# A change to a kernel

A Trainium2 kernel in raw Bass. Each change is traced through the code before it is run; then its result is given, and at the end why.

## The inputs

From the reference program:

~~~python
kernel_name = 'mk_conv_preact_d2_conv_nchw128_r2_985831'
~~~

The reference program's inputs, by name, type and shape:

~~~text
x: float32 [16, 64, 64, 64]
L0_conv_w_in: float32 [128, 64]
L0_conv_b_in: float32 [128]
L0_conv_kg_w1: float32 [128, 128]
L0_conv_kg_b1: float32 [128]
L0_conv_kg_w2: float32 [1152, 128]
L0_conv_kg_b2: float32 [1152]
L0_conv_w_out: float32 [64, 128]
L0_conv_b_out: float32 [64]
L1_conv_w_off: float32 [18, 64, 3, 3]
L1_conv_b_off: float32 [18]
L1_conv_w_mask: float32 [9, 64, 3, 3]
L1_conv_b_mask: float32 [9]
L1_conv_w_def: float32 [64, 64, 3, 3]
L1_conv_w_1x1: float32 [64, 91, 1, 1]
L1_conv_b_1x1: float32 [64]
L1_conv_bn_gamma: float32 [64]
L1_conv_bn_beta: float32 [64]
L1_conv_bn_mean: float32 [64]
L1_conv_bn_var: float32 [64]
~~~

## The kernel

This version passes the check below. Parts that the changes do not touch are left out, as marked.

~~~python
from contextlib import ExitStack
import concourse.bass as bass
from concourse import mybir
F32 = mybir.dt.float32
I32 = mybir.dt.int32
ALU = mybir.AluOpType
ACT = mybir.ActivationFunctionType
B, C, H, W = 16, 64, 64, 64
HID = 2 * C
PIX = H * W
KK = 9
CH = 512
NCH = PIX // CH
ROWS = CH // W
TILES = CH // 128
NT = PIX // 128
PW = W + 2
TR = H + 1
REC = 2 * C
# ... lines 20 to 24 left out
KERNEL_STEPS = 7 + PE_TAPS
PAIRS = KK // 2
GROUPS = PAIRS + 1
COPIES = GROUPS + 1
# ... lines 29 to 34 stand in the diff
    ((1, "last_row"), (1, "to_table 0"), (2, "offsets 0"), (3, "to_table 1"), (3, "offsets 1"),
     (4, "to_table 2"), (5, "to_pixels 0"), (5, "to_table 3"), (6, "offsets 2"),
     (7, "offsets 3"), (8, "to_table 4"), (8, "finish"), (KK, "to_pixels 1")),
    ((1, "offsets 4"), (2, "offsets 5"), (2, "to_table 5"), (3, "to_pixels 2"), (4, "offsets 6"), (4, "to_table 6"),
     (5, "offsets 7"), (6, "to_table 7"), (7, "to_pixels 3"), (8, "finish")),
    ((1, "points 0"), (2, "points 1"), (2, "next_indices"), (3, "points 2"), (4, "hidden 0"), (5, "hidden 1"),
     (6, "hidden 2"), (7, "hidden 3"), (8, "finish")),
# ... lines 42 to 44 left out
def group(b, g, plan, sample, steps):
    done = 0
    for units, step in plan:
        if units > done:
            sample(b, g, done, units)
            done = units
        name, _, number = step.partition(" ")
        if name in steps:
            steps[name](b, g, int(number or 0))
    if done < KK:
        sample(b, g, done, KK)
GN_STEPS = 7
MEAN, VAR, POOL, UNITS, KERN = 400, 401, 402, 403, 404
MATH_STEPS = 17
IDX_STEP = 11
# ... lines 60 to 65 stand in the diff
    x = ins["x"].rearrange("b c h w -> b c (h w)")
    y = out.rearrange("b c h w -> b c (h w)")
    with ExitStack() as ctx:
        def sb(name, shape, dt=F32):
            return ctx.enter_context(nc.sbuf_tensor(name, shape, dt))
        def ps(name):
            return ctx.enter_context(nc.psum_tensor(name, [128, CH], F32))
        def sem(name):
            return ctx.enter_context(nc.semaphore(name))
        ident = sb("ident", [128, 128])
# ... lines 76 to 84 left out
        w_last = sb("w_last", [C + OM, C])
        vec = sb("vec", [128, 8])
        b_1x1 = sb("b_1x1", [C, 1])
# ... lines 88 to 93 stand in the diff
        bn_scale = sb("bn_scale", [C, 1])
        bn_shift = sb("bn_shift", [C, 1])
        bn_tmp = sb("bn_tmp", [C, 1])
# ... lines 97 to 103 left out
        xb = sb("xb", [128, 2, PIX])
# ... lines 105 to 113 left out
        gmean1 = sb("gmean1", [128, 1])
        nmean1 = sb("nmean1", [128, 1])
        rinv1 = sb("rinv1", [128, 1])
# ... lines 117 to 119 left out
        np1 = sb("np1", [128, PW, PW])
        np_runs = np1[:, :, :].rearrange("p r x -> p (r x)")
# ... lines 122 to 130 left out
        idx = sb("idx", [128, 2 * NCH, KK, TILES], I32)
        wgt = sb("wgt", [128, 2 * NCH, KK, TILES, 4])
        w_def = wgt[:, :, :, :, :].rearrange("p g k t d -> p (g k t d)")[0:C, 0:KK * C]
        ixu = sb("ixu", [128, 2, KK, TILES], I32)
        gat = sb("gat", [128, KK, TILES * 2 * REC])
        pairs = sb("pairs", [128, PAIRS, TILES, 2 * C])
        single = sb("single", [128, TILES // 2, 2 * C])
# ... lines 138 to 143 stand in the diff
        yo_ps = ps("yo_ps")
        tr_ps = ps("tr_ps")
        om_ps = ps("om_ps")
        wgt_ps = ps("wgt_ps")
        rstd1 = wgt_ps[:, CH - 1:CH]
        conv_ps = [(tr_ps, om_ps), (z_ps, wgt_ps)]
        weights_in, late_in, x_first = sem("weights_in"), sem("late_in"), sem("x_first")
        cleared, consts_set = sem("cleared"), sem("consts_set")
        border_out = sem("border_out")
        set_chain = sem("set_chain")
        set_dve, set_pe, set_act = sem("set_dve"), sem("set_pe"), sem("set_act")
        x_in = [sem("x_in_lower"), sem("x_in_upper")]
        x_stat_done, kernel_dve, kernel_pe, kernel_act = sem("x_stat_done"), sem("kernel_dve"), sem("kernel_pe"), sem("kernel_act")
        n0_done, xh_mm, xh_done = sem("n0_done"), sem("xh_mm"), sem("xh_done")
        conv, taps_mm = sem("conv"), sem("taps_mm")
        clip, mished = sem("clip"), sem("mished")
# ... lines 160 to 167 stand in the diff
        px_mm, px_done = sem("px_mm"), sem("px_done")
        math, first_math = sem("math"), sem("first_math")
        ixu_done = sem("ixu_done")
        gathered = [sem(f"gathered{k}") for k in range(KK)]
        wgt_done = sem("wgt_done")
        scaled, summed, tap_mm, tap_done, z_mm = sem("scaled"), sem("summed"), sem("tap_mm"), sem("tap_done"), sem("z_mm")
        zs_done, oc_done, oc_out = sem("zs_done"), sem("oc_done"), sem("oc_out")
        WEIGHTS = {
            "pair2": pair2[:, :], "vec": vec[:, :], "w_in": w_in[:, :], "kg_w1": kg_w1[:, :], "kg_w2": kg_w2[:, :, :],
            "kg_b2": kg_b2[:, :], "ident": ident[:, :],
# ... lines 178 to 197 left out
        def _(sp):
            sp.sem_inc(rec_out[0], 16)
            sp.sem_inc(rec_out[1], 16)
            sp.sem_inc(last_out, 16)
            sp.sem_inc(oc_out, 16)
            def load_x(n, h):
                if not is_first(n):
                    sp.wait_ge(x_in[h], n * 16)
                sp.dma_start(xb[C * h:C * h + C, n % 2, :], x[n, :, :] if isinstance(n, int) else x[bass.ds(n, 1), :, :].rearrange("o c p -> (o c) p")).then_inc(x_in[h], 16)
            def store_last(n):
                sp.wait_ge(last_rec, n + 1)
                dst = table_rows[bass.ds((n % 2) * (TR * PW) + PIX, 2 * LAST), :].rearrange("(t p) d -> p t d", p=LAST)
                sp.dma_start(dst, rec_l[:, :].rearrange("p (t d) -> p t d", t=2)).then_inc(last_out, 16)
            def store_chunks(n, s):
                for j in range(2):
                    c = s * 2 + j
# ... lines 214 to 219 stand in the diff
                sp.dma_start(dst, oc[:, :]).then_inc(oc_out, 16)
            sp.dma_start(xb[C:, 0, 0:PIX // 2], x[0, :, 0:PIX // 2]).then_inc(x_first, 16)
            sp.dma_start(xb[C:, 0, PIX // 2:], x[0, :, PIX // 2:]).then_inc(x_in[1], 16)
            for name, tile in WEIGHTS.items():
                sp.dma_start(tile, ins[name]).then_inc(weights_in, 16)
            for name, tile in LATE.items():
                sp.dma_start(tile, ins[name]).then_inc(late_in, 16)
            load_x(0, 0)
            sp.wait_ge(cleared, 2)
            zero_runs = table_rows[TR * PW:, :].rearrange("(a p n) d -> a p (n d)", a=2, p=65)
            zeros = np_runs[0:65, 0:zero_runs.shape[2]]
            for a in range(2):
# ... lines 232 to 240 stand in the diff
                    load_x(b + 2, 1)
                for g in range(0, 4):
                    store_out(b, g)
                if more:
                    store_last(b + 1)
                    store_chunks(b + 1, 0)
                    store_chunks(b + 1, 1)
                store_out(b, 4)
                if more:
                    store_chunks(b + 1, 2)
                    store_chunks(b + 1, 3)
# ... lines 252 to 260 left out
            sp.wait_ge(oc_out, 16 * (B * NCH + 1))
            sp.wait_ge(rec_out[0], B * REC_SLOT + 16)
            sp.wait_ge(rec_out[1], B * REC_SLOT + 16)
            sp.wait_ge(last_out, 16 * (B + 1))
            sp.wait_ge(border_out, 32)
        @block.gpsimd
        def _(pool):
            pool.memset(xh[:, :, :], 0.0).then_inc(cleared, 1)
            pool.memset(np1[:, :, :], 0.0).then_inc(cleared, 1)
            pool.wait_ge(border_out, 32)
            def image(b):
                pool.wait_ge(rec_out[0], b * REC_SLOT + (REC_SLOT + 16))
                pool.wait_ge(rec_out[1], b * REC_SLOT + (REC_SLOT + 16))
                pool.wait_ge(last_out, b * 16 + 32)
                for two in range(0, NCH // 2):
                    for i in range(2):
                        q = b * NCH + two * 2 + i
                        pool.wait_ge(ixu_done, q + 1)
                        for k in range(KK):
                            if k in THROTTLE:
                                pool.wait_ge(tap_mm, q * GROUPS + THROTTLE[k])
                            for t in range(TILES):
                                pool.indirect_dma_start(gat[:, k, t * 2 * REC:(t + 1) * 2 * REC], None, table_rows,
                                                        bass.IndirectOffsetOnAxis(ixu[:, i, k, t:t + 1], 0)).then_inc(gathered[k], 16)
# ... lines 285 to 287 left out
        def _(pe):
            pe.sem_inc(xh_mm, 2)
            pe.sem_inc(yo_mm, 2)
            pe.sem_inc(tr_mm, 2)
            pe.sem_inc(px_mm, 2)
            pe.sem_inc(tap_mm, GROUPS)
            pe.sem_inc(z_mm, 2)
# ... lines 295 to 314 left out
            def banks_free(n):
                pe.wait_ge(x1_done, n * NCH + 1)
                pe.wait_ge(rec_done, n * NCH + 1)
                pe.wait_ge(px_done, n * NCH + 1)
            def hidden(n, s):
                if s == 0 and n == 1:
                    pe.wait_ge(set_dve, 1)
                elif s == 0 and n > 1:
                    banks_free(n)
                for j in range(2):
                    q = n * NCH + s * 2 + j
                    pe.wait_ge(n0_done, q + 2)
                    pe.wait_ge(xh_done, q + 1)
                    pe.matmul(hidden_ps(n, j)[:, :], w_in[C:, :], n0[C:, j, :], start=True, stop=True).then_inc(xh_mm, 1)
            def taps(n, s, j, buf=0):
# ... lines 330 to 337 left out
            def project(n, s, buf=0):
                for j in range(2):
                    q = n * NCH + s * 2 + j
# ... lines 341 to 346 stand in the diff
                pe.matmul(xh_ps[:, 0:1], pair2[:, :], aggr1[:, 0:1], start=True, stop=True).then_inc(gn_pe, 1)
            def group_var(n):
                pe.wait_ge(gn_dve, n * GN_STEPS + 4)
                pe.matmul(xh_ps[:, 1:2], pair2[:, :], sq1[:, :], start=True, stop=True).then_inc(gn_pe, 1)
            def last_row(n):
                pe.wait_ge(np_done, n * 2 + 2)
                for t in range(2):
                    m = pe.transpose(xh_ps[0:LAST, (t + 1) * REC:(t + 2) * REC], np_runs[:, PIX + t * LAST:PIX + (t + 1) * LAST], ident[:, :])
                m.then_inc(last_mm, 1)
            def to_table(n, c, kernels_of=None):
                q = n * NCH + c
                if c == 0 and kernels_of is not None:
                    pe.wait_ge(kernel_dve, kernels_of * KERNEL_STEPS + 7)
                if c == 0:
                    pe.wait_ge(np_done, n * 2 + 2)
                pe.wait_ge(rec_done, q + 1)
# ... lines 363 to 368 stand in the diff
                                  start=(i == 0), stop=(i == 5))
                if hi == 6:
                    m.then_inc(om_mm, 1)
            def to_pixels(n, s):
                pe.wait_ge(om_done, n * NCH + s * 2 + 2)
                for t in range(2 * TILES):
                    m = pe.transpose(xh_ps[:, t * OM:(t + 1) * OM], omc[:, t // TILES, t % TILES * 128:(t % TILES + 1) * 128], ident[0:OM, 0:OM])
                m.then_inc(px_mm, 2)
            def first_pixels(n, c):
                if c == 0:
                    pe.wait_ge(last_rec, n + 1)
                pe.wait_ge(om_done, n * NCH + c + 1)
                pe.wait_ge(px_done, n * NCH + c + 1)
                for t in range(TILES):
                    m = pe.transpose(xh_ps[:, t * OM:(t + 1) * OM], omc[:, c % 2, t * 128:(t + 1) * 128], ident[0:OM, 0:OM])
                m.then_inc(px_mm, 1)
# ... lines 385 to 389 left out
            def product(b, g, p):
                q = b * NCH + g
                pe.wait_ge(tap_done, q * COPIES + (p + 3 if p < PAIRS else COPIES + 2))
                if p < PAIRS:
                    pe.matmul(z_ps[0:C, :], w_pair[:, p, :], val[:, p % 2, :], start=(p == 0), stop=False).then_inc(z_mm, 1)
                else:
                    pe.matmul(z_ps[0:C, :], w_last[:, :], cat[0:C + OM, b % 2, span(g)], start=False, stop=True).then_inc(z_mm, 1)
            def sample(b, g, lo=0, hi=KK):
# ... lines 398 to 423 left out
            for s in range(NCH // 2):
                for j in range(2):
                    taps(0, s, j, s % 2)
                if s > 0:
                    project(0, s - 1, (s - 1) % 2)
# ... lines 429 to 433 left out
            project(0, NCH // 2 - 1, 1)
            x_var(1)
            x_norm(1)
# ... lines 437 to 469 stand in the diff
                    steps["x_var"] = lambda b, g, i: x_var(b + 2)
# ... lines 471 to 483 stand in the diff
            image(B - 1, False, False)
        @block.scalar
        def _(act):
            act.sem_inc(xh_done, 2)
            act.sem_inc(px_done, 1)
            act.sem_inc(tap_done, 2)
            act.sem_inc(zs_done, 1)
            act.sem_inc(rec_done, 1)
            act.sem_inc(om_act, 2)
            act.wait_ge(weights_in, ALL_WEIGHTS)
            act.wait_ge(consts_set, 3)
            act.activation(bn_tmp[:, :], bn_var, ACT.Sqrt, bias=eps_c[0:C, :]).then_inc(set_act, 1)
            def x_var(n):
                act.wait_ge(kernel_pe, n * 5 + 2)
                act.activation(std0[:, :], steps_ps(n)[:, VAR:VAR + 1], ACT.Sqrt, bias=eps_c[:, :]).then_inc(kernel_act, 1)
            def x_norm(n):
                act.wait_ge(kernel_pe, n * 5 + 3)
                act.activation(pooled[:, :], steps_ps(n)[:, POOL:POOL + 1], ACT.Identity, bias=b_in).then_inc(kernel_act, 1)
            def hidden_units(n):
                act.wait_ge(kernel_pe, n * 5 + 4)
                act.activation(hcx[:, :], steps_ps(n)[:, UNITS:UNITS + 1], ACT.Relu, bias=kg_b1).then_inc(kernel_act, 1)
            def hidden(n, s):
                if s == 0 and n > 0:
                    act.wait_ge(conv, n * (NCH * CONV_STEPS) + 1)
                for j in range(2):
                    act.wait_ge(xh_mm, n * NCH + s * 2 + (j + 3))
                    act.activation(inner(xh, 0, 128, (s * 2 + j) * ROWS + 1, 1), hidden_ps(n, j)[:, :].rearrange("p (r w) -> p r w", r=ROWS),
                                   ACT.Identity, bias=b_in).then_inc(xh_done, 1)
            def exp(n, s, buf=0):
# ... lines 513 to 516 left out
            def ln(n, s, buf=0):
                u = mish[buf]
                for j in range(2):
                    act.wait_ge(exp_done, n * NCH + s * 2 + (j + 1))
                    act.activation(u[:, j, :], u[:, j, :], ACT.Ln, bias=one_c[:, :]).then_inc(ln_done, 1)
            def tanh(n, s, buf=0):
                u = mish[buf]
                for j in range(2):
                    act.wait_ge(ln_done, n * NCH + s * 2 + (j + 1))
                    act.activation(u[:, j, :], u[:, j, :], ACT.Tanh).then_inc(tanh_done, 1)
            def group_var(n):
                act.wait_ge(gn_pe, n * 2 + 2)
# ... lines 529 to 536 stand in the diff
                act.activation(rec_l[:, :], xh_ps[0:LAST, REC:3 * REC], ACT.Copy).then_inc(last_rec, 1)
            def to_table(n, c):
# ... lines 539 to 547 stand in the diff
                act.activation(omc[0:MROW, j, :], bank[0:MROW, :], ACT.Identity, bias=b_om[0:MROW, :])
                act.activation(omc[MROW:OM, j, :], bank[MROW:OM, :], ACT.Tanh, bias=half_bom[MROW:OM, :], scale=0.5).then_inc(om_act, 1)
                act.wait_ge(om_act, q + 3)
                act.activation(omc[MROW:OM, j, :], omc[MROW:OM, j, :], ACT.Identity, bias=half_c[MROW:OM, :], scale=0.5).then_inc(om_done, 1)
            def to_pixels(n, s):
                q0 = n * NCH + s * 2
                act.wait_ge(px_mm, q0 + 4)
                act.activation(px[:, bass.ds(s * (2 * TILES), 2 * TILES), :],
                               xh_ps[:, 0:2 * TILES * OM].rearrange("p (t o) -> p t o", o=OM), ACT.Copy).then_inc(px_done, 2)
                act.activation(cat[C:C + OM, n % 2, bass.ds(s * (2 * CH), 2 * CH)], omc[:, :, :].rearrange("p j c -> p (j c)"), ACT.Copy).then_inc(cat_done, 2)
            def first_pixels(n, c):
                q = n * NCH + c
                act.wait_ge(px_mm, q + 3)
                act.activation(px[:, c * TILES:(c + 1) * TILES, :], xh_ps[:, 0:TILES * OM].rearrange("p (t o) -> p t o", o=OM), ACT.Copy).then_inc(px_done, 1)
                act.wait_ge(om_done, q + 1)
                act.activation(cat[C:C + OM, n % 2, span(c)], omc[:, c % 2, :], ACT.Copy).then_inc(cat_done, 1)
# ... lines 564 to 577 stand in the diff
                        p = k // 2 - 1
                        act.wait_ge(tap_mm, q * GROUPS + (GROUPS + p + 1))
                        act.activation(val[:, p % 2, :], tap_ps[p % 2][:, :], ACT.Copy).then_inc(tap_done, 1)
                    if k == KK - 1:
                        act.wait_ge(tap_mm, q * GROUPS + 2 * GROUPS)
                        for h in range(2):
                            act.activation(cat[0:C, b % 2, span(g)].rearrange("p (t h x) -> p t h x", h=2, x=128)[:, :, h, :],
                                           tap_ps[PAIRS % 2][C * h:C * h + C, 0:CH // 2].rearrange("p (t x) -> p t x", x=128), ACT.Copy).then_inc(tap_done, 1)
# ... lines 586 to 588 left out
                act.activation(zs[:, :], z_ps[0:C, :], ACT.Silu, bias=bn_shift[:, :], scale=bn_scale[:, :]).then_inc(zs_done, 1)
# ... lines 590 to 593 left out
            hidden(0, 0)
            x_norm(0)
            hidden(0, 1)
            hidden_units(0)
            for s in range(2, NCH // 2):
                hidden(0, s)
            for s in range(NCH // 2):
                exp(0, s, s % 2)
                ln(0, s, s % 2)
                tanh(0, s, s % 2)
            x_var(1)
            x_norm(1)
# ... lines 606 to 648 stand in the diff
            for b in range(0, B - 2):
                image(b, True, True)
            image(B - 2, True, False)
            image(B - 1, False, False)
        @block.vector
        def _(dve):
            dve.sem_inc(x1_done, 1)
            dve.sem_inc(oc_done, 1)
            dve.sem_inc(conv, 1)
            dve.sem_inc(n0_done, 1)
            dve.sem_inc(summed, KK)
            dve.memset(eps_c[:, :], EPS).then_inc(consts_set, 1)
            dve.memset(half_c[:, :], 0.5).then_inc(consts_set, 1)
            dve.memset(one_c[:, :], 1.0).then_inc(consts_set, 1)
            def hidden(n, s):
                for j in range(2):
                    q = n * NCH + s * 2 + j
                    dve.wait_ge(xh_mm, q + 1)
                    dve.tensor_scalar(n0[C:, j, :], xb[C:, n % 2, span(s * 2 + j)], mr0[C:, 0:1], mr0[C:, 1:2],
                                      ALU.subtract, ALU.mult).then_inc(n0_done, 1)
            def x_stats(n, s):
# ... lines 670 to 673 left out
                for j in range(2):
                    dve.bn_stats(stat0[C:, bass.ds(s * 2 + j, 1), :].rearrange("p o s -> p (o s)"), xb[C:, n % 2, span(s * 2 + j)]).then_inc(x_stat_done, 1)
# ... lines 676 to 678 left out
            def x_var(n):
                done = n * KERNEL_STEPS
                dve.wait_ge(kernel_pe, n * 5 + 1)
                dve.tensor_copy(mr0[C:, 0:1], steps_ps(n)[C:, MEAN:MEAN + 1]).then_inc(kernel_dve, 1)
                dve.tensor_tensor(dev0[C:, :], aggr0[C:, 0:1], steps_ps(n)[C:, MEAN:MEAN + 1], ALU.subtract).then_inc(kernel_dve, 1)
                dve.wait_ge(kernel_dve, done + 3)
                dve.scalar_tensor_tensor(sq0[C:, :], dev0[C:, :], dev0[C:, :], aggr0[C:, 1:2], ALU.mult, ALU.add).then_inc(kernel_dve, 1)
            def x_norm(n):
                done = n * KERNEL_STEPS
                dve.wait_ge(kernel_act, n * 3 + 1)
                dve.reciprocal(mr0[C:, 1:2], std0[C:, :]).then_inc(kernel_dve, 1)
                dve.wait_ge(kernel_dve, done + 5)
                dve.tensor_tensor(dev0[C:, :], dev0[C:, :], mr0[C:, 1:2], ALU.mult).then_inc(kernel_dve, 1)
            def kernels(n):
                done = n * KERNEL_STEPS
                dve.wait_ge(kernel_pe, n * 5 + 5)
                dve.tensor_tensor(kb[:, :], steps_ps(n)[:, KERN:KERN + KK], kg_b2[:, :], ALU.add).then_inc(kernel_dve, 1)
                dve.wait_ge(kernel_dve, done + 7)
                for k in range(PE_TAPS):
                    dve.tensor_scalar(diag[:, k, :], ident[:, :], kb[:, k:k + 1], None, ALU.mult).then_inc(kernel_dve, 1)
            def convolve(n, s, row, buf=0):
                q0 = n * NCH + s * 2
                for k in range(3 * row, 3 * row + 3):
                    for j in range(2):
# ... lines 703 to 708 left out
                        dve.scalar_tensor_tensor(acc, src, kb[:, k:k + 1], acc, ALU.mult, ALU.add).then_inc(conv, 1)
# ... lines 710 to 716 left out
            def project(n, s, buf=0):
                for j in range(2):
                    dve.wait_ge(tanh_done, n * NCH + s * 2 + (j + 1))
                    dve.tensor_tensor(mish[buf][:, j, :], mish[buf][:, j, :], conv_ps[buf][j][:, :], ALU.mult).then_inc(mished, 1)
            def residual(n, s):
                if s == 0:
                    dve.wait_ge(x_in[0], n * 16 + 16)
                for j in range(2):
# ... lines 725 to 727 left out
                    dve.scalar_tensor_tensor(own, (xh_ps, yo_ps)[j][:, :], b_out, own, ALU.add, ALU.add).then_inc(x1_done, 1)
                    dve.wait_ge(x1_done, q + 2)
# ... lines 730 to 733 left out
            def group_var(n):
                dve.wait_ge(gn_pe, n * 2 + 1)
                dve.tensor_copy(gmean1[:, :], xh_ps[:, 0:1]).then_inc(gn_dve, 1)
                dve.tensor_tensor(dev1[:, :], aggr1[:, 0:1], xh_ps[:, 0:1], ALU.subtract).then_inc(gn_dve, 1)
                dve.wait_ge(gn_dve, n * GN_STEPS + 3)
                dve.scalar_tensor_tensor(sq1[:, :], dev1[:, :], dev1[:, :], aggr1[:, 1:2], ALU.mult, ALU.add).then_inc(gn_dve, 1)
            def normalise(n):
                dve.wait_ge(gn_act, n + 1)
                dve.reciprocal(rinv1[:, :], std1[:, :]).then_inc(gn_dve, 1)
                dve.wait_ge(gn_dve, n * GN_STEPS + 5)
# ... lines 744 to 752 stand in the diff
                    dve.wait_ge(counter, before + i)
                slots = bass.ds((n % 2) * NCH + g0, groups)
                tiles = bass.ds(g0 * TILES, groups * TILES)
                if part == 0:
                    dve.wait_ge(px_done, n * NCH + (g0 + groups + 1))
                    then(1, dve.tensor_tensor(pt[:, tiles, :], px[:, tiles, 0:2 * KK], grid[:, tiles, :], ALU.add))
                    then(2, dve.tensor_scalar(pt[:, tiles, :], pt[:, tiles, :], -1.0, float(H), ALU.max, ALU.min))
# ... lines 760 to 762 left out
                    then(6, dve.tensor_tensor(fl[:, tiles, :], fl[:, tiles, :], w0[:, tiles, :], ALU.subtract))
                if part == 1:
# ... lines 765 to 767 left out
                    then(10, dve.scalar_tensor_tensor(fl[:, tiles, 0:KK], fl[:, tiles, 0:KK], float(PW), fl[:, tiles, KK:2 * KK], ALU.mult, ALU.add))
                    then(11, dve.tensor_scalar(idx[:, slots, :, :].rearrange("p g k t -> p g t k"),
                                               fl[:, tiles, 0:KK].rearrange("p (g t) k -> p g t k", g=groups),
                                               base[:, bass.ds(n, 1)], None, ALU.add))
                if part == 2:
                    then(12, dve.tensor_tensor(w0[:, tiles, 0:KK], w0[:, tiles, 0:KK], px[:, tiles, MROW:OM], ALU.mult))
                    then(13, dve.tensor_tensor(pt[:, tiles, 0:KK], pt[:, tiles, 0:KK], px[:, tiles, MROW:OM], ALU.mult))
                    wx, wy = (w0, pt), (w0, pt)
                    for d in range(4):
                        then(14 + d, dve.tensor_tensor(
                            wgt[:, slots, :, :, d].rearrange("p g k t -> p g t k"),
                            wx[d // 2][:, tiles, KK:2 * KK].rearrange("p (g t) k -> p g t k", g=groups),
# ... lines 780 to 786 stand in the diff
                p, half = k // 2, k % 2
                total = pairs[:, p, :, half * C:half * C + C] if p < PAIRS else single[:, :, :].rearrange("p t (h c) -> p (t h) c", h=2)
                dve.wait_ge(scaled, q * KK + (k + 1))
                dve.tensor_reduce(total, gat[:, k, :].rearrange("p (t d c) -> p t c d", t=TILES, d=4),
                                  mybir.AxisListType.X, ALU.add).then_inc(summed, 1)
            def sample(b, g, lo=0, hi=KK):
                q = b * NCH + g
                if lo == 0:
                    if g == 0:
                        dve.wait_ge(math, b * MATH_STEPS + MATH_STEPS)
                    dve.tensor_copy(wgt_ps[:, 0:KK * TILES * 4], wgt[:, bass.ds(q % (2 * NCH), 1), :, :, :].rearrange("p o k t d -> p (o k t d)")).then_inc(wgt_done, 1)
                    dve.wait_ge(wgt_done, q + 1)
                for k in range(lo, hi):
                    patch = gat[:, k, :].rearrange("p (n c) -> p n c", c=C)
                    wk = wgt_ps[:, k * TILES * 4:(k + 1) * TILES * 4]
                    dve.wait_ge(gathered[k], q * (16 * TILES) + 16 * TILES)
                    dve.tensor_tensor(patch, patch, wk.unsqueeze(2).to_broadcast([128, TILES * 4, C]), ALU.mult).then_inc(scaled, 1)
# ... lines 804 to 807 left out
            def finish(b, g):
# ... lines 809 to 811 left out
                dve.tensor_tensor(oc[:, :], zs[:, :], xb[0:C, b % 2, span(g)], ALU.add).then_inc(oc_done, 1)
# ... lines 813 to 839 left out
            dve.sem_inc(set_dve, 1)
            dve.wait_ge(set_act, 1)
            then(dve.reciprocal(bn_scale[:, :], bn_tmp[:, :]))
            then(dve.tensor_tensor(bn_scale[:, :], bn_scale[:, :], gamma, ALU.mult))
            then(dve.tensor_tensor(bn_shift[:, :], b_1x1[:, :], bn_mean, ALU.subtract))
            then(dve.tensor_tensor(bn_shift[:, :], bn_shift[:, :], bn_scale[:, :], ALU.mult))
            then(dve.tensor_tensor(bn_shift[:, :], bn_shift[:, :], beta, ALU.add))
            then(dve.tensor_scalar(half_bom[:, :], b_om, 0.5, None, ALU.mult))
            dve.sem_inc(set_dve, 1)
            x_var(1)
            residual(0, NCH // 2 - 1)
            x_norm(1)
            dve.wait_ge(border_out, 32)
# ... lines 853 to 866 stand in the diff
                         "project": lambda b, g, i: project(b + 1, g - 1),
                         "residual": lambda b, g, i: residual(b + 1, g - 1), "group_mean": lambda b, g, i: group_mean(b + 1),
                         "group_var": lambda b, g, i: group_var(b + 1), "normalise": lambda b, g, i: normalise(b + 1),
                         "points": lambda b, g, i: points(b + 1, i)} if more else {}
                if further:
                    steps["hidden"] = lambda b, g, i: hidden(b + 2, i)
                    steps["x_stats"] = lambda b, g, i: x_stats(b + 2, g)
                    steps["x_mean"] = lambda b, g, i: x_mean(b + 2)
# ... lines 875 to 884 stand in the diff
                finish(b, NCH - 1)
            for b in range(0, B - 2):
                image(b, True, True)
# ... lines 888 to 944 left out
~~~

## The check

Each version is built for the chip and then run in the instruction-level simulator with its race detector on. The run must end, and the outputs must be finite and agree with the reference within bounds. A version can fail by a data race, a semaphore race, a deadlock, NaN or inf, wrong values, a read of memory that it has not written, or a refusal by the build. The simulator fills memory that was never written with NaN and refuses most reads of bytes that still belong to an earlier tile.

## Change 1, to the kernel above

~~~diff
--- before.py
+++ after.py
@@ -29,6 +29,14 @@
 PLAN_FIRST = ((1, "taps 0"), (2, "taps 1"), (5, "convolve 2"), (6, "exp"), (7, "ln"), (7, "x_stats"), (8, "tanh"))
 PLAN_BLOCK0 = ((1, "project"), (1, "taps 0"), (2, "taps 1"), (4, "residual"), (5, "convolve 2"), (6, "exp"),
                (7, "ln"), (7, "x_stats"), (8, "tanh"), (8, "finish"))
+PLAN_START = (
+    ((1, "taps 0"), (2, "taps 1"), (3, "first_offsets 2"), (5, "first_offsets 3"), (5, "convolve 2"), (6, "first_pixels 1"), (6, "exp"),
+     (6, "first_offsets 4"), (7, "ln"), (7, "x_stats"), (7, "first_points 2"), (8, "tanh"), (8, "first_offsets 5"), (KK, "first_pixels 2")),
+    ((1, "project"), (1, "taps 0"), (2, "taps 1"), (3, "first_points 3"), (4, "residual"), (4, "first_offsets 6"), (5, "convolve 2"),
+     (6, "exp"), (6, "first_offsets 7"), (7, "ln"), (7, "x_stats"), (8, "tanh"), (8, "finish"), (KK, "first_pixels 3")),
+    ((1, "project"), (1, "taps 0"), (2, "taps 1"), (3, "first_points 4"), (4, "residual"), (5, "convolve 2"),
+     (6, "exp"), (7, "ln"), (7, "x_stats"), (8, "tanh"), (8, "finish")),
+)
 PLAN_NORM = ((1, "project"), (1, "x_mean"), (3, "x_var"), (4, "residual"), (4, "group_mean"), (5, "x_norm"),
              (6, "group_var"), (6, "hidden_units"), (7, "kernel_taps"), (8, "finish"), (8, "normalise"), (KK, "kernels"))
 PLAN_PREPARE = (
@@ -60,6 +68,10 @@
 THROTTLE = {0: 1, 2: 2, 4: 3, 6: 4, 7: 5}
 REC_SLOT = 16 * NCH // 2
 LAST = (TR * PW - PIX) // 2
+FIRST_ROWS = 16
+FIRST_GROUPS = ((0, 1), (1, 1), (2, 2), (4, 2), (6, 2))
+BY_DVE = (1, 3)
+ACT_COPIES = tuple(sum(c not in BY_DVE for c in range(n + 1)) for n in range(NCH))
 def build(nc, ins, out):
     table = nc.dram_tensor("patch_table", (2 * TR, PW, REC), F32).ap()
     table_rows = table.rearrange("r x d -> (r x) d")
@@ -88,6 +100,7 @@
         kg_b2 = sb("kg_b2", [HID, KK])
         w_pair = sb("w_pair", [128, PAIRS, C])
         eps_c = sb("eps_c", [128, 1])
+        tanh_c = sb("tanh_c", [128, 1])
         half_c = sb("half_c", [128, 1])
         one_c = sb("one_c", [128, 1])
         half_bom = sb("half_bom", [OM, 1])
@@ -138,6 +151,8 @@
         val = sb("val", [128, 2, CH])
         oc = sb("oc", [C, CH])
         mish = [uc, gat[:, 1, :].rearrange("p (j c) -> p j c", j=2)]
+        def stage(c):
+            return gat[:, 2 + c // 2, c % 2 * CH:(c % 2 + 1) * CH]
         tap_ps = [ps("tap_ps0"), ps("tap_ps1")]
         z_ps = ps("z_ps")
         xh_ps = ps("xh_ps")
@@ -160,8 +175,8 @@
         exp_done, ln_done, tanh_done = sem("exp_done"), sem("ln_done"), sem("tanh_done")
         yo_mm, x1_done, st_done = sem("yo_mm"), sem("x1_done"), sem("st_done")
         gn_dve, gn_pe, gn_act = sem("gn_dve"), sem("gn_pe"), sem("gn_act")
-        np_done = sem("np_done")
-        tr_mm, rec_done = sem("tr_mm"), sem("rec_done")
+        np_first, np_done = sem("np_first"), sem("np_done")
+        tr_mm, rec_done, rec_dve = sem("tr_mm"), sem("rec_done"), sem("rec_dve")
         rec_out = [sem("rec_out0"), sem("rec_out1")]
         last_mm, last_rec, last_out = sem("last_mm"), sem("last_rec"), sem("last_out")
         om_mm, om_act, om_done, cat_done = sem("om_mm"), sem("om_act"), sem("om_done"), sem("cat_done")
@@ -214,6 +229,13 @@
                     sp.wait_ge(rec_done, n * NCH + s * 2 + (j + 2))
                     dst = table_rows[bass.ds((n % 2) * (TR * PW) + c * CH, CH), :].rearrange("(t p) d -> p t d", p=128)
                     sp.dma_start(dst, rec[:, j, :, :]).then_inc(rec_out[j], 16)
+            def first_chunk(c):
+                if c in BY_DVE:
+                    sp.wait_ge(rec_dve, BY_DVE.index(c) + 1)
+                else:
+                    sp.wait_ge(rec_done, ACT_COPIES[c] + 1)
+                dst = table_rows[c * CH:(c + 1) * CH, :].rearrange("(t p) d -> p t d", p=128)
+                sp.dma_start(dst, stage(c).rearrange("p (t d) -> p t d", t=TILES)).then_inc(rec_out[c % 2], 16)
             def store_out(b, g):
                 sp.wait_ge(oc_done, b * NCH + g + 2)
                 dst = y[b, :, span(g)] if isinstance(b, int) else y[bass.ds(b, 1), :, span(g)].rearrange("o c p -> (o c) p")
@@ -232,9 +254,10 @@
                 sp.dma_start(zero_runs[a], zeros).then_inc(border_out, 16)
             for h in (1, 0):
                 load_x(1, h)
-            store_last(0)
-            for s in range(0, NCH // 2):
-                store_chunks(0, s)
+            for c in range(0, NCH):
+                if c == 2:
+                    store_last(0)
+                first_chunk(c)
             def image(b, more, load):
                 if load:
                     sp.wait_ge(np_done, b * 2 + 2)
@@ -341,6 +364,8 @@
                     pe.wait_ge(mished, q + 1)
                     if n == 0 and s > 0:
                         pe.wait_ge(x1_done, s * 2 + 1)
+                    if n == 1 and j == 0 and s < 2:
+                        pe.wait_ge(px_done, s * 2 + 7)
                     pe.matmul((xh_ps, yo_ps)[j][:, :], w_out[:, :], mish[buf][:, j, :], start=True, stop=True).then_inc(yo_mm, 1)
             def group_mean(n):
                 pe.wait_ge(gn_dve, n * GN_STEPS + 1)
@@ -363,6 +388,24 @@
                 for t in range(TILES):
                     m = pe.transpose(tr_ps[:, t * 128:(t + 1) * 128], np_runs[:, c * CH + t * 128:c * CH + (t + 1) * 128], ident[:, :])
                 m.then_inc(tr_mm, 1)
+            def first_table(c):
+                if c == 0:
+                    pe.wait_ge(np_first, 2)
+                elif c == 1:
+                    pass
+                elif c - 2 in BY_DVE:
+                    pe.wait_ge(rec_dve, BY_DVE.index(c - 2) + 1)
+                else:
+                    pe.wait_ge(rec_done, ACT_COPIES[c - 2] + 1)
+                bank = (tr_ps, z_ps)[c % 2]
+                for t in range(TILES):
+                    m = pe.transpose(bank[:, t * 128:(t + 1) * 128], np_runs[:, c * CH + t * 128:c * CH + (t + 1) * 128], ident[:, :])
+                m.then_inc(tr_mm, 1)
+            def first_offsets(c):
+                if c % 2 == 0 and c >= 6:
+                    pe.wait_ge(x1_done, NCH + 1 + c - 6 + 2)
+                pe.wait_ge(om_act, c + 2)
+                offsets(0, c, 1)
             def offsets(n, c, j, lo=0, hi=6):
                 for i in range(lo, hi):
                     m = pe.matmul((om_ps, yo_ps)[j][0:OM, :], w_om[:, i, :], inner(np1, 0, 128, c * ROWS + 2 * (i // 3), i % 3),
@@ -437,33 +480,30 @@
             group_mean(0)
             group_var(0)
             hidden_units(1)
+            first_table(0)
+            offsets(0, 0, 0, 0, 3)
+            first_table(1)
+            offsets(0, 0, 0, 3, 6)
+            last_row(0)
+            first_table(2)
+            first_table(3)
+            first_pixels(0, 0)
+            for c in range(4, NCH):
+                first_table(c)
             kernels(1)
-            last_row(0)
-            to_table(0, 0)
-            offsets(0, 0, 0, 0, 3)
-            to_table(0, 1)
-            offsets(0, 0, 0, 3, 6)
-            to_table(0, 2)
-            hidden(1, 0)
-            to_table(0, 3)
-            first_pixels(0, 0)
-            to_table(0, 4)
-            hidden(1, 1)
-            for c in range(5, NCH):
-                to_table(0, c)
-            for s in range(2, NCH // 2):
+            pe.wait_ge(rec_done, ACT_COPIES[NCH - 1] + 1)
+            for s in range(NCH // 2):
                 hidden(1, s)
             offsets(0, 1, 1)
             first_pixels(0, 1)
-            for s in range(1, NCH // 2):
-                for j in range(2):
-                    offsets(0, s * 2 + j, j)
-                to_pixels(0, s)
             def image(b, more, further):
                 steps = {"taps": lambda b, g, i: taps(b + 1, g, i), "project": lambda b, g, i: project(b + 1, g - 1),
                          "group_mean": lambda b, g, i: group_mean(b + 1), "group_var": lambda b, g, i: group_var(b + 1),
                          "last_row": lambda b, g, i: last_row(b + 1), "to_table": lambda b, g, i: to_table(b + 1, i, b + 2 if further else None),
                          "offsets": lambda b, g, i: offsets(b + 1, i, i % 2), "to_pixels": lambda b, g, i: to_pixels(b + 1, i)} if more else {}
+                if b == 0:
+                    steps["first_offsets"] = lambda b, g, i: first_offsets(i)
+                    steps["first_pixels"] = lambda b, g, i: to_pixels(0, i)
                 if further:
                     steps["hidden"] = lambda b, g, i: hidden(b + 2, i)
                     steps["x_mean"] = lambda b, g, i: x_mean(b + 2)
@@ -471,13 +511,17 @@
                     steps["x_norm"] = lambda b, g, i: x_norm(b + 2)
                     steps["hidden_units"] = lambda b, g, i: hidden_units(b + 2)
                     steps["kernel_taps"] = lambda b, g, i: kernels(b + 2)
-                group(b, 0, PLAN_FIRST, sample, steps)
-                for g in range(1, 4):
-                    group(b, g, PLAN_BLOCK0, sample, steps)
+                if b == 0:
+                    for g in range(0, 3):
+                        group(b, g, PLAN_START[g], sample, steps)
+                else:
+                    group(b, 0, PLAN_FIRST, sample, steps)
+                    for g in range(1, 3):
+                        group(b, g, PLAN_BLOCK0, sample, steps)
+                group(b, 3, PLAN_BLOCK0, sample, steps)
                 group(b, 4, PLAN_NORM, sample, steps)
                 for i in range(3):
                     group(b, 5 + i, PLAN_PREPARE[i], sample, steps)
-            banks_free(1)
             for b in range(0, B - 2):
                 image(b, True, True)
             image(B - 2, True, False)
@@ -529,8 +573,9 @@
                 act.activation(std1[:, :], xh_ps[:, 1:2], ACT.Sqrt, bias=eps_c[:, :]).then_inc(gn_act, 1)
             def normalise(n):
                 act.wait_ge(gn_dve, n * GN_STEPS + 6)
-                act.activation(np1[C:, 0:H, 1:1 + W], xb[C:, n % 2, :].rearrange("p (r w) -> p r w", r=H),
-                               ACT.Identity, bias=nmean1[C:, :], scale=rinv1[C:, :]).then_inc(np_done, 1)
+                for r0, r1, done in ((0, FIRST_ROWS, np_first), (FIRST_ROWS, H, np_done)) if n == 0 else ((0, H, np_done),):
+                    act.activation(np1[C:, r0:r1, 1:1 + W], xb[C:, n % 2, r0 * W:r1 * W].rearrange("p (r w) -> p r w", w=W),
+                                   ACT.Identity, bias=nmean1[C:, :], scale=rinv1[C:, :]).then_inc(done, 1)
             def last_row(n):
                 act.wait_ge(last_mm, n + 1)
                 act.wait_ge(last_out, n * 16 + 16)
@@ -539,9 +584,12 @@
                 act.wait_ge(tr_mm, n * NCH + (c + 3))
                 act.wait_ge(rec_out[c % 2], (n * (NCH // 2) + c // 2) * 16 + 16)
                 act.activation(rec[:, c % 2, :, :].rearrange("p t d -> p (t d)"), tr_ps[:, :], ACT.Copy).then_inc(rec_done, 1)
+            def first_table(c):
+                act.wait_ge(tr_mm, c + 3)
+                act.activation(stage(c), (tr_ps, z_ps)[c % 2][:, :], ACT.Copy).then_inc(rec_done, 1)
             def offsets(n, c, j):
                 q = n * NCH + c
-                bank = (om_ps, yo_ps)[j]
+                bank = om_ps if j == 0 and (n > 0 or c == 0) else yo_ps
                 act.wait_ge(om_mm, q + 1)
                 if j == 0 and q > 0:
                     act.wait_ge(cat_done, q)
@@ -564,14 +612,18 @@
             def indices(q):
                 act.activation(ixu[:, bass.ds(q % 2, 1), :, :].rearrange("p o k t -> p (o k t)"),
                                idx[:, bass.ds(q % (2 * NCH), 1), :, :].rearrange("p o k t -> p (o k t)"), ACT.Copy).then_inc(ixu_done, 1)
+            def first_index(i):
+                act.wait_ge(first_math, i * MATH_STEPS + IDX_STEP)
+                indices(FIRST_GROUPS[i][0])
             def next_indices(n):
                 act.wait_ge(math, n * MATH_STEPS + IDX_STEP)
                 indices(n * NCH)
             def sample(b, g, lo=0, hi=KK, within=True):
                 q = b * NCH + g
-                if within and lo == 0:
-                    if q == 0:
-                        act.wait_ge(math, MATH_STEPS)
+                if within and lo == 0 and q > 0:
+                    for i, (g0, _) in enumerate(FIRST_GROUPS):
+                        if q + 1 == g0:
+                            act.wait_ge(first_math, i * MATH_STEPS + IDX_STEP)
                     indices(q + 1)
                 for k in range(lo, hi):
                     if k % 2 == 0 and k > 0:
@@ -606,43 +658,44 @@
             group_var(0)
             hidden_units(1)
             normalise(0)
+            act.activation(tanh_c[:, :], half_c[:, :], ACT.Tanh)
+            act.wait_ge(set_dve, 2)
+            first_table(0)
             last_row(0)
-            act.wait_ge(set_dve, 2)
-            to_table(0, 0)
-            to_table(0, 1)
             offsets(0, 0, 0)
-            to_table(0, 2)
-            hidden(1, 0)
-            to_table(0, 3)
+            first_table(2)
             first_pixels(0, 0)
-            to_table(0, 4)
-            hidden(1, 1)
-            for c in range(5, NCH):
-                to_table(0, c)
-            act.wait_ge(first_math, IDX_STEP)
-            act.activation(ixu[:, 0, :, :], idx[:, 0, :, :], ACT.Copy).then_inc(ixu_done, 1)
-            for s in range(2, NCH // 2):
+            for c in range(4, NCH):
+                first_table(c)
+            act.sem_inc(rec_done, len(BY_DVE))
+            first_index(0)
+            for s in range(NCH // 2):
                 hidden(1, s)
             offsets(0, 1, 1)
             first_pixels(0, 1)
-            for s in range(1, NCH // 2):
-                for j in range(2):
-                    offsets(0, s * 2 + j, j)
-                to_pixels(0, s)
+            first_index(1)
             def image(b, more, further):
                 steps = {"exp": lambda b, g, i: exp(b + 1, g), "ln": lambda b, g, i: ln(b + 1, g), "tanh": lambda b, g, i: tanh(b + 1, g),
                          "group_var": lambda b, g, i: group_var(b + 1), "normalise": lambda b, g, i: normalise(b + 1),
                          "last_row": lambda b, g, i: last_row(b + 1), "to_table": lambda b, g, i: to_table(b + 1, i),
                          "next_indices": lambda b, g, i: next_indices(b + 1),
                          "offsets": lambda b, g, i: offsets(b + 1, i, i % 2), "to_pixels": lambda b, g, i: to_pixels(b + 1, i)} if more else {}
+                if b == 0:
+                    steps["first_offsets"] = lambda b, g, i: offsets(0, i, i % 2)
+                    steps["first_pixels"] = lambda b, g, i: to_pixels(0, i)
                 if further:
                     steps["hidden"] = lambda b, g, i: hidden(b + 2, i)
                     steps["x_var"] = lambda b, g, i: x_var(b + 2)
                     steps["x_norm"] = lambda b, g, i: x_norm(b + 2)
                     steps["hidden_units"] = lambda b, g, i: hidden_units(b + 2)
-                group(b, 0, PLAN_FIRST, sample, steps)
-                for g in range(1, 4):
-                    group(b, g, PLAN_BLOCK0, sample, steps)
+                if b == 0:
+                    for g in range(0, 3):
+                        group(b, g, PLAN_START[g], sample, steps)
+                else:
+                    group(b, 0, PLAN_FIRST, sample, steps)
+                    for g in range(1, 3):
+                        group(b, g, PLAN_BLOCK0, sample, steps)
+                group(b, 3, PLAN_BLOCK0, sample, steps)
                 group(b, 4, PLAN_NORM, sample, steps)
                 for i in range(3):
                     group(b, 5 + i, PLAN_PREPARE[i], (sample, sample, sample_end)[i], steps)
@@ -744,9 +797,13 @@
                 dve.scalar_tensor_tensor(nmean1[:, :], gmean1[:, :], -1.0, rinv1[:, :], ALU.mult, ALU.mult).then_inc(gn_dve, 1)
                 dve.tensor_copy(rstd1, rinv1[:, :]).then_inc(gn_dve, 1)
                 dve.wait_ge(gn_dve, n * GN_STEPS + 7)
-                dve.scalar_tensor_tensor(np1[0:C, 1:1 + H, 1:1 + W],
-                                         xb[0:C, n % 2, :].rearrange("p (r w) -> p r w", r=H), gmean1[0:C, :],
-                                         rstd1[0:C, :].unsqueeze(2).to_broadcast([C, H, W]), ALU.subtract, ALU.mult).then_inc(np_done, 1)
+                for r0, r1, done in ((0, FIRST_ROWS, np_first), (FIRST_ROWS, H, np_done)) if n == 0 else ((0, H, np_done),):
+                    dve.scalar_tensor_tensor(np1[0:C, 1 + r0:1 + r1, 1:1 + W],
+                                             xb[0:C, n % 2, r0 * W:r1 * W].rearrange("p (r w) -> p r w", w=W), gmean1[0:C, :],
+                                             rstd1[0:C, :].unsqueeze(2).to_broadcast([C, r1 - r0, W]), ALU.subtract, ALU.mult).then_inc(done, 1)
+            def first_table(c):
+                dve.wait_ge(tr_mm, c + 3)
+                dve.tensor_copy(stage(c), (tr_ps, z_ps)[c % 2][:, :]).then_inc(rec_dve, 1)
             def points_of(n, part, counter, before, g0, groups):
                 def then(i, inst):
                     inst.then_inc(counter, 1)
@@ -780,7 +837,8 @@
                             wy[d % 2][:, tiles, 0:KK].rearrange("p (g t) k -> p g t k", g=groups), ALU.mult))
             def points(n, part):
                 points_of(n, part, math, n * MATH_STEPS, 0, NCH)
-            def first_points(i, g0, groups):
+            def first_points(i):
+                g0, groups = FIRST_GROUPS[i]
                 for part in range(3):
                     points_of(0, part, first_math, i * MATH_STEPS, g0, groups)
             def add_corners(q, k):
@@ -853,14 +911,13 @@
             group_mean(0)
             group_var(0)
             normalise(0)
+            for c in BY_DVE:
+                first_table(c)
+            first_points(0)
             kernels(1)
-            hidden(1, 0)
-            hidden(1, 1)
-            first_points(0, 0, 1)
-            for s in range(2, NCH // 2):
+            for s in range(NCH // 2):
                 hidden(1, s)
-            for i, (g0, groups) in enumerate(((1, 1), (2, 2), (4, 2), (6, 2))):
-                first_points(i + 1, g0, groups)
+            first_points(1)
             dve.sem_inc(math, MATH_STEPS)
             def image(b, more, further):
                 steps = {"convolve": lambda b, g, i: convolve(b + 1, g, i),
@@ -875,10 +932,17 @@
                     steps["x_var"] = lambda b, g, i: x_var(b + 2)
                     steps["x_norm"] = lambda b, g, i: x_norm(b + 2)
                     steps["kernels"] = lambda b, g, i: kernels(b + 2)
+                if b == 0:
+                    steps["first_points"] = lambda b, g, i: first_points(i)
                 steps["finish"] = lambda b, g, i: finish(b, g - 1)
-                group(b, 0, PLAN_FIRST, sample, steps)
-                for g in range(1, 4):
-                    group(b, g, PLAN_BLOCK0, sample, steps)
+                if b == 0:
+                    for g in range(0, 3):
+                        group(b, g, PLAN_START[g], sample, steps)
+                else:
+                    group(b, 0, PLAN_FIRST, sample, steps)
+                    for g in range(1, 3):
+                        group(b, g, PLAN_BLOCK0, sample, steps)
+                group(b, 3, PLAN_BLOCK0, sample, steps)
                 group(b, 4, PLAN_NORM, sample, steps)
                 for i in range(3):
                     group(b, 5 + i, PLAN_PREPARE[i], sample, steps)
~~~

### Trace

1. Hunks in order.
- Plans: `PLAN_START` moves the offsets, pixels and points of image 0 for chunks 2 to 7 into groups 0 to 2.
- Constants: `BY_DVE = (1, 3)`; `ACT_COPIES` = (1,1,2,2,3,4,5,6).
- Buffers: `tanh_c`; `stage(c)` in `gat[:, 2..5]`.
- Semaphores: `np_first`, `rec_dve`.
- SP: `first_chunk` replaces `store_chunks(0, s)`.
- PE: a px_done wait in `project`; `first_table`, `first_offsets`; a reordered prologue; `banks_free(1)` removed.
- ACT: `normalise` split for n == 0; `first_table`; a bank choice in `offsets`; `first_index`; changed `sample`; `act.sem_inc(rec_done, len(BY_DVE))`.
- DVE: the same split, `first_table`, `first_points(i)`, and the plans.

2. Shapes. `gat[:, k, :]` holds 4*2*128 = 1024 floats, so two 512-float stages fit per k, and c = 7 lands in k = 5. `"p (t d) -> p t d"` with t = 4 gives d = 128 = REC. `mish[1]` uses k = 1, so it does not overlap. Gathers rewrite k = 2..5 only after `pool.wait_ge(rec_out[0], ... REC_SLOT + 16)`: 64 + 16 = 80, which is the initial 16 plus four stores of 16. That full count closes the reuse of the stages.

3. Does `np_first` cover chunks 0 and 1? Chunk 1 ends at flat 1023; 1023 // 66 = row 15. The lower half writes rows 1..16 and the upper half rows 0..15. `offsets(0, 0, ...)` reads rows 0..9. `pe.wait_ge(np_first, 2)` needs one increment from ACT and one from DVE. Chunk 2 onward follows `last_row`, which waits for np_done 2. Closed.

4. Bank reuse in `first_table`. Even chunks use tr_ps and odd chunks z_ps. PE waits: c=2 rec_done 2; c=3 rec_dve 1; c=4 rec_done 3; c=5 rec_dve 2; c=6 rec_done 4; c=7 rec_done 5. rec_done starts at 1, and ACT copies 0, 2, 4, 5 bring it to 2, 3, 4, 5. Each wait names the copy that frees the bank. tr_mm starts at 2, and readers wait for c + 3. The first z_ps write follows `pe.wait_ge(mished, q + 1)` of project(0, 3), so the earlier reader has finished.

5. Does the prologue deadlock? PE: table 0, offsets, table 1, offsets, last_row, tables 2 and 3, first_pixels(0,0), tables 4..7. ACT: table 0, last_row, offsets, table 2, first_pixels, tables 4..7. DVE: tables 1 and 3, then first_points(0), waiting for px_done 2. Each wait points to something earlier in the other queue, so there is no cycle.

6. yo_ps inside the groups. `first_offsets(c)` calls `offsets(0, c, 1)`, so PE writes yo_ps; ACT's `bank` for n = 0, c > 0 is yo_ps as well. PE waits om_act >= c + 2, and om_act starts at 2, so chunk c-1 has been read. project(1,0) waits px_done 7: 1 + 1 + 1 + 2 + 2, after to_pixels(0,2), which PE issues at the end of group 0. project(1,1) waits for 9, after to_pixels(0,3). first_offsets(6) waits x1_done 8 + 1 + 2 = 11, which is residual(1,0); DVE does that at unit 4 and PE waits there at unit 4. Chunk 7 and to_pixels(0,3), which rewrites xh_ps, follow on PE. Closed.

7. Points and indices. first_points 2 waits px_done 2+2+1 = 5 at unit 7; ACT's pixels 1 come at unit 6. first_points 3 needs 7, available at the end of group 0; first_points 4 needs 9, at the end of group 1. ACT waits first_math at q = 1, 3, 5 for i = 2, 3, 4; these steps are done in groups 0, 1, 2. ixu: slots 0 and 1 before the image, then `indices(q + 1)` from q = 1. Counts match. omc reuse: c = 2, 4, 6 wait cat_done 2, 4, 6, and first_pixels and to_pixels give those.

8. Moved `kernels(1)`: `steps_ps` is in left-out lines, so its bank is not guessed at. PE's `hidden(1, s)` waits for n0_done, which DVE gives after its `kernels(1)`.

9. `tanh_c` reads half_c after `consts_set` 3; nothing reads its result, so it is a table warm-up.

10. Now rec_done. Six ACT copies make 7, and `act.sem_inc(rec_done, len(BY_DVE))` adds 2 for 9. It stands straight after the loop `for c in range(4, NCH): first_table(c)`, with no wait on rec_done between. The Trainium skill's PSUM page separates engine instructions from sequencer-only semaphore ops: the sequencer waits only for earlier instructions to be dispatched, so a trailing increment is not a completion signal.

11. Consequence with numbers. ACT passes `act.wait_ge(tr_mm, 10)` and dispatches copy 7, taking several hundred ns for 512 columns; the +2 may fire then. With copies 0, 2, 4, 5, 6 complete rec_done is 6, and the +2 makes it 8. `first_chunk(7)` waits `rec_done, ACT_COPIES[7] + 1` = 7, and so does PE's `pe.wait_ge(rec_done, ACT_COPIES[NCH - 1] + 1)`. Both can be met while copy 7 is still writing stage(7) and reading z_ps. If copy 6 is also in flight, 5 + 2 = 7 meets first_chunk(6)'s 6 as well.

12. Does another line repair that order? Chunk 5 is safe, since PE's table 7 waited for rec_done 5. For 6 and 7 no printed line orders the bare increment after the copies. By contrast `points_of` waits on its counter after every step before `dve.sem_inc(math, MATH_STEPS)`. So the wait for 7 can be met by two different increments: copy 7's own and the bare one. The store of stage(7) could then read unfinished bytes, but the ambiguity lies in the semaphore first.

13. Weighing. Counts, banks, plans and index order all close. What stays open is the bare increment on rec_done, which races with the completion increments of copies 6 and 7 against waits of 6 and 7. If the increment is treated as ordered behind ACT's earlier work, the version would run right. The forecast is a semaphore race on rec_done, with the data race on stage(7) as its follow-on.

Verdict before the run: it fails with a semaphore race (chance of passing: 42 in 100).

### Result

The version failed with a semaphore race.

~~~text
SemaphoreRace: SP (I-96) waits for semaphore $135 rec_done >= 6, which can be met by Activation (I-23610) (incremented it to 6) and also by Activation (I-23613) (incremented it to 9): on hardware the wait may pass after either.
~~~

## Trying a fix

Steps 10 and 11 found it: SP (I-96) is `first_chunk(6)` waiting for `rec_done` 6; Activation (I-23610) is copy 6, and Activation (I-23613) is `act.sem_inc(rec_done, len(BY_DVE))`, counted to 9. ACT must see all six copies complete, at 7, before that increment.

~~~diff
--- before.py
+++ after.py
@@ -668,4 +668,5 @@
             for c in range(4, NCH):
                 first_table(c)
+            act.wait_ge(rec_done, ACT_COPIES[NCH - 1] + 1)
             act.sem_inc(rec_done, len(BY_DVE))
             first_index(0)
~~~

The initial 1 and ACT's six copies make 7 without the bare increment, so the new wait can end. The +2 then follows every increment counted by waits up to 7, and the total stays 9 for image 1. All six copies are already queued before the wait, so it adds no cycle. The remaining risk is a data race that this one hid, most likely around the moved `kernels(1)` or the removed `banks_free(1)`, whose banks rest on left-out lines. Chance of passing: 77 in 100.

The patched version passed the check.

The run confirms that waiting for 7 ahead of the bare increment cures the semaphore race; no data race showed behind it, though the patched version was not run on a chip. By the same rule the increment could instead stand behind ACT's `hidden(1, s)` loop, whose `xh_mm` waits already follow PE's wait for 7 (not run).

## Why change 1 failed

An increment that a wait does not count, but that can help to meet it, is safe only when ordered after that wait or after the increments it counts. The Trainium skill's PSUM page says that the sequencer waits for earlier instructions to be dispatched, not completed. In the older prologue each of the eight `to_table` copies raised `rec_done` itself. A chip could be harmed: SP might store `stage(6)` or `stage(7)` unfinished (not run).

The trace in hindsight. The forecast was right. Steps 10 and 11 decided it: the bare increment behind the `first_table` loop, and "5 + 2 = 7 meets first_chunk(6)'s 6", which is the wait in the message. The counts hold in the recount: px_done 7 and 9, x1_done 11.

Step 8 rests on left-out lines and says so. The result settles the doubt in step 13 whether the increment counts as ordered behind ACT's earlier work: the checker says not. The follow-on race on `stage(7)` was not reported; in the patched version the increment waits for copy 7 to complete, and the check passes.

To carry over. When some producers of a counted semaphore move to another engine and a bare increment makes up the count, check it against every wait on that semaphore. For each wait that it can help to meet, either the wait's number includes it, as with an increment placed ahead of the counted ones, or it is ordered after that wait or after the completion of the increments that the wait counts. Standing merely behind the counted instructions on the same queue is not enough.
